# A change to a kernel

A Trainium2 kernel in raw Bass. Each change is traced through the code before it is run; then its result is given, and at the end why.

## The inputs

From the reference program:

~~~python
kernel_name = 'mk_seq_postln_d2_jaxref_r8_15b184'
~~~

The reference program's inputs, by name, type and shape:

~~~text
L0_attn_x: float32 [4, 1024, 128]
L0_attn_Wqkv: float32 [384, 128]
L0_attn_Wout: float32 [128, 128]
L0_ffn_Wg: float32 [8, 128]
L0_ffn_W1: float32 [8, 256, 128]
L0_ffn_W2: float32 [8, 256, 128]
L0_ffn_W3: float32 [8, 128, 256]
L1_attn_w_qkv: float32 [384, 128]
L1_attn_w_out: float32 [128, 128]
L1_attn_b_out: float32 [128]
L1_ffn_rW1: float32 [128, 256]
L1_ffn_rb1: float32 [256]
L1_ffn_rW2: float32 [256, 4]
L1_ffn_rb2: float32 [4]
L1_ffn_We1: float32 [4, 128, 512]
L1_ffn_be1: float32 [4, 512]
L1_ffn_We2: float32 [4, 512, 128]
L1_ffn_be2: float32 [4, 128]
~~~

## The kernel

This version passes the check below. Parts that the changes do not touch are left out, as marked.

~~~python
from contextlib import ExitStack
import numpy as np
import concourse.bass as bass
from concourse import mybir
ALU = mybir.AluOpType
ACT = mybir.ActivationFunctionType
AXX = mybir.AxisListType.X
F32 = mybir.dt.float32
F32R = mybir.dt.float32r
U32 = mybir.dt.uint32
P = 128
B, T, D, H = 4, 1024, 128, 16
DK = D // H
NTOK = B * T
CH = 512
TPC = CH // P
CPB = T // CH
KT = T // P
NT = NTOK // P
HG = 4
G = H // HG
NG = B * G
SLOT = 32
E0, F0 = 8, 256
E1, F1 = 4, 512
NH = E0 * F0 // P
assert NH == E1 * F1 // P
SCALE = float(DK) ** -0.5
CLIP = 10.0
EPS = 1e-5
NS = 2
NP = 4
AHEAD = 2
CP = 6
PAIRS = KT * HG
PAIRS_STEP = 2
SB = 3
PAIR_HEADS = (2, 0, 3, 1)
ROWS = 2 * SLOT
class Causal:
    HEADS = (0, 2, 1, 3)
    LEAD = 3
    NORM_PREV, DIVIDE_PREV, SAVE_PREV = 2, 4, 0
    SAVE_0, NORM_0, DIVIDE_0 = 4, 6, 8
    def __init__(self, sem):
        self.n = 0
        pieces = []
        for qc in range(CPB):
            d = qc * TPC
            for kt in range(d):
                pieces += [("full", [(qc, kt, j, 0, CH)]) for j in self.HEADS]
            pieces += [("first", [(qc, d, j, 0, CH)]) for j in self.HEADS]
            pieces += [("edges", [(qc, d + 3, j, 0, P), (qc, d + 1, j, P, 3 * P)]) for j in self.HEADS]
            pieces += [("twins", [(qc, d + 2, j, 0, 2 * P), (qc, d + 2, j + 1, 2 * P, 2 * P)]) for j in (0, 2)]
        self.slots = [pieces[k:k + 3] for k in range(0, len(pieces), 3)]
        self.N = len(self.slots)
        assert len(pieces) == 3 * self.N and self.N % 2 == 0 and self.N % CP == 0
        self.last_kt = [qc * TPC + 2 for qc in range(CPB)]
        self.where, ends = {}, {}
        for n, slot in enumerate(self.slots):
            for bk, (_, parts) in enumerate(slot):
                for qc, kt, j, off, w in parts:
                    self.where[qc, kt, j] = n, bk, off, CH - w, w
                    ends[qc, kt] = n
        last = {(qc, kt): (kt == self.last_kt[qc], kt) for qc, kt in ends}
        self.blocks_at = [sorted((b for b in ends if ends[b] == n), key=lambda b: (b[0], last[b]))
                          for n in range(self.N)]
        self.V = len(ends)
        self.first_chunk = sum(b[0] == 0 for b in ends)
        self.clips = []
        for slot in self.slots:
            runs = []
            for bk, (kind, _) in enumerate(slot):
                if runs and runs[-1][0] == kind:
                    runs[-1][2] += 1
                else:
                    runs.append([kind, bk, 1])
            self.clips.append(runs)
        self.loads = 4 * HG
        self.stacks_loaded = [sem(f"l0_stacks_loaded{p}") for p in range(2)]
        self.zeroed = sem("l0_zeroed")
        self.v_staged = sem("l0_v_staged")
        self.scores_ready = sem("l0_scores_ready")
        self.exp_done = sem("l0_exp_done")
        self.clip_done = sem("l0_clip_done")
        self.pv_done = sem("l0_pv_done")
        self.o_saved = sem("l0_o_saved")
        self.spare_ready = sem("l0_spare_ready")
        self.spare_free = sem("l0_spare_free")
        self.chain = sem("l0_chain")
        self.normed = sem("l0_normed")
    def order_of(self, n):
        out = []
        for k in range(2):
            for bk, (_, parts) in enumerate(self.slots[n]):
                for qc, kt, j, off, w in parts[k:k + 1]:
                    out.append((bk, j, kt, (qc + 1) * CH - w, w, off))
        return out
    def read_by(self, n):
        k = n if n >= 0 else n + self.N
        return sum(len(b) for b in self.blocks_at[:k + 2]) - (0 if n >= 0 else self.V)
    def values_before(self, i):
        return self.V * i
class Full:
    FIRST = PAIRS - 2 * PAIRS_STEP
    TURN_STEPS = (9, 1)
    NORM_0, NORM_PREV = 10, 2
    def __init__(self, sem):
        self.n = 1
        self.steps = [(qc, kt, qc * CH, CH, kt == KT - 1) for qc in range(CPB) for kt in range(KT)]
        self.S = len(self.steps)
        assert self.S % NP == 0 and self.S * PAIRS_STEP == PAIRS
        self.last = [s for s, x in enumerate(self.steps) if x[4]]
        self.E = HG * self.S
        self.gap = HG * (self.last[0] + 1)
        self.zeroed = sem("l1_zeroed")
        self.loads = 1 + HG
        self.stacks_loaded = [sem(f"l1_stacks_loaded{p}") for p in range(2)]
        self.v_staged = sem("l1_v_staged")
        self.ring_ready = sem("l1_ring_ready")
        self.ring_free = sem("l1_ring_free")
        self.negmax_ready = [sem(f"l1_negmax_ready{h}") for h in range(CPB)]
        self.aug_kept = [sem(f"l1_aug_kept{h}") for h in range(CPB)]
        self.aug_loaded = [[sem(f"l1_aug_loaded{p}{h}") for h in range(CPB)] for p in range(2)]
        self.scores_ready = sem("l1_scores_ready")
        self.exp_done = sem("l1_exp_done")
        self.pv_done = sem("l1_pv_done")
        self.o_saved = sem("l1_o_saved")
        self.chain = sem("l1_chain")
        self.normed = sem("l1_normed")
    def values_before(self, i):
        return NP + self.S * i
    def ring_base(self, i):
        if isinstance(i, int) and i == 0:
            return self.FIRST
        return (PAIRS + 2) * i + self.FIRST - 1
    def ring_slot(self, i, k):
        return (self.FIRST + k) % 2 if isinstance(i, int) and i == 0 else (self.FIRST - 1 + k) % 2
    def score_bank(self, e):
        return (e + (e >= self.gap)) % SB
    def score_room(self, e):
        n = e + (e >= self.gap)
        skipped = sum(g in (n - 2, n - 1) for g in (-1, self.gap))
        return e - 2 + skipped
    def pairs_at(self, s, nxt):
        first = PAIRS_STEP * (s - 2)
        if first < 0:
            return [(0, first + k + PAIRS) for k in range(PAIRS_STEP)]
        return [(1, first + k) for k in range(PAIRS_STEP)] if nxt else []
class Chain:
    def __init__(self, eng, sem):
        self.eng, self.sem, self.base, self.n = eng, sem, 0, 0
    def at(self, base):
        self.base, self.n = base, 0
    def link(self, ins, apart=None):
        self.n += 1
        ins.then_inc(self.sem, 1)
        self.eng.wait_ge(self.sem, self.base + self.n)
        if apart is not None:
            self.eng.sem_inc(apart, 1)
def build_program(nc, d, out):
    with ExitStack() as ctx:
        def sb(name, shape, dt=F32):
            return ctx.enter_context(nc.sbuf_tensor(name, shape, dt))
        def sem(name):
            return ctx.enter_context(nc.semaphore(name))
        with ExitStack() as overlay:
            bank = [overlay.enter_context(nc.psum_tensor(f"bank{i}", [P, CH], F32)) for i in range(4)]
            pair = [overlay.enter_context(nc.psum_tensor(f"hid_pair{i}", [P, 2, CH], F32)) for i in range(2)]
            hbank = [pair[0][:, 0, :], pair[0][:, 1, :], pair[1][:, 0, :], pair[1][:, 1, :]]
        with ExitStack() as overlay:
            causal_o = overlay.enter_context(nc.psum_tensor("causal_o", [P, CH], F32))
            spare = overlay.enter_context(nc.psum_tensor("spare", [P, CH], F32))
            triple = [overlay.enter_context(nc.psum_tensor(f"triple{i}", [P, 3, CH], F32)) for i in range(2)]
        with ExitStack() as overlay:
            sbank = [overlay.enter_context(nc.psum_tensor(f"score{i}", [P, CH], F32)) for i in range(SB)]
            full_o = overlay.enter_context(nc.psum_tensor("full_o", [P, CH], F32))
            ring = [overlay.enter_context(nc.psum_tensor(f"max_pair{i}", [P, 2, CH], F32)) for i in range(2)]
        ident = sb("ident", [P, P])
# ... lines 180 to 194 left out
        x_tm = sb("x_tm", [P, NT, D])
# ... lines 196 to 210 left out
        with ExitStack() as overlay:
            def osb(name, shape, dt=F32):
                return overlay.enter_context(nc.sbuf_tensor(name, shape, dt))
# ... lines 214 to 222 left out
            with ExitStack() as layer_only:
                cprobs = [layer_only.enter_context(nc.sbuf_tensor(f"cprobs{k}", [P, 3, CH], F32)) for k in range(CP)]
            with ExitStack() as layer_only:
                probs = [layer_only.enter_context(nc.sbuf_tensor(f"probs{k}", [P, HG, CH], F32)) for k in range(NP)]
        with ExitStack() as overlay:
# ... lines 228 to 247 left out
            expert_raw = osb("expert_raw", [2 * E0, E0, P])
            with ExitStack() as layer_only:
                rope_a = layer_only.enter_context(nc.sbuf_tensor("rope_a", [P, T], F32))
                rope_b = layer_only.enter_context(nc.sbuf_tensor("rope_b", [P, T], F32))
                rot = [layer_only.enter_context(nc.sbuf_tensor(f"rot{i}", [P, CH], F32)) for i in range(4)]
            with ExitStack() as layer_only:
                rh = layer_only.enter_context(nc.sbuf_tensor("rh", [P, 2, CH], F32))
                we2 = layer_only.enter_context(nc.sbuf_tensor("we2", [P, NH, P], F32))
        q_scr0 = nc.dram_tensor("q_scr0", [B, 2, P, T], F32, kind="Internal").ap()
        k_scr0 = nc.dram_tensor("k_scr0", [B, 2, P, T], F32, kind="Internal").ap()
        q_scr1 = nc.dram_tensor("q_scr1", [B, H, SLOT, T], F32, kind="Internal").ap()
        k_scr1 = nc.dram_tensor("k_scr1", [B, H, 3 * DK + 2, T], F32, kind="Internal").ap()
        aug_scr = nc.dram_tensor("aug_scr", [2, CPB, P, SLOT], F32, kind="Internal").ap()
        const_loaded = sem("const_loaded")
        w_loaded = sem("w_loaded")
        raw_loaded = [sem(f"raw_loaded{k}") for k in range(2)]
        we2_loaded = sem("we2_loaded")
        rope_loaded = sem("rope_loaded")
        rows_ready = sem("rows_ready")
# ... lines 267 to 270 left out
        FILLS = 1
# ... lines 272 to 276 left out
        class Stage:
            def __init__(self, n):
                self.x_turned = sem(f"st{n}_x_turned")
                self.xt_ready = sem(f"st{n}_xt_ready")
                self.qkv_ready = sem(f"st{n}_qkv_ready")
                self.halves_hi = sem(f"st{n}_halves_hi")
                self.halves_lo = sem(f"st{n}_halves_lo")
                self.v_saved = sem(f"st{n}_v_saved")
                self.stored = sem(f"st{n}_stored")
                self.done = sem(f"st{n}_done")
                if n == 0:
                    self.x_in = [sem(f"st0_x_in{p}") for p in range(2)]
                    self.pair_stored = [sem(f"st0_pair_stored{p}") for p in range(2)]
                    return
                self.norm = sem(f"st{n}_norm")
                self.o_in = sem(f"st{n}_o_in")
                self.o_turned = sem(f"st{n}_o_turned")
                self.ot_ready = sem(f"st{n}_ot_ready")
                self.o_proj = sem(f"st{n}_o_proj")
                self.router_in = sem(f"st{n}_router_in")
                self.gate_pre = sem(f"st{n}_gate_pre")
                self.gate_exp = sem(f"st{n}_gate_exp")
                self.gates = sem(f"st{n}_gates")
                self.gates_turned = sem(f"st{n}_gates_turned")
                self.gate_t = sem(f"st{n}_gate_t")
                self.gbc_ready = sem(f"st{n}_gbc_ready")
                self.gbc_saved = sem(f"st{n}_gbc_saved")
                self.h_ready = sem(f"st{n}_h_ready")
                self.x_upper = sem(f"st{n}_x_upper")
                self.x_lower = sem(f"st{n}_x_lower")
                self.router_h = sem(f"st{n}_router_h")
                self.s_done = sem(f"st{n}_s_done")
                self.hid_ready = sem(f"st{n}_hid_ready")
                self.y_done = sem(f"st{n}_y_done")
                self.y_saved = sem(f"st{n}_y_saved")
                self.y_turned = sem(f"st{n}_y_turned")
                self.stats = sem(f"st{n}_stats")
                self.rstd = sem(f"st{n}_rstd")
                self.stats2 = sem(f"st{n}_stats2")
                self.rstd2 = sem(f"st{n}_rstd2")
                self.norm2 = sem(f"st{n}_norm2")
                self.chain = sem(f"st{n}_chain")
                self.back_chain = sem(f"st{n}_back_chain")
                self.pool_chain = sem(f"st{n}_pool_chain")
                if n == 1:
                    self.u_done = sem("st1_u_done")
                    self.x_kept = sem("st1_x_kept")
                    self.rot_done = sem("st1_rot_done")
                    self.rot_sum = sem("st1_rot_sum")
                    self.qk_ready = sem("st1_qk_ready")
                    self.v_ready = sem("st1_v_ready")
                    self.xt2_turned = sem("st1_xt2_turned")
                    self.xt2_ready = sem("st1_xt2_ready")
                else:
                    self.rh_ready = sem("st2_rh_ready")
        stages = [Stage(n) for n in range(3)]
        block = ctx.enter_context(nc.Block())
        FIRST = [(ident, "ident"), (w_qkv0, "w_qkv0")]
        CONSTS = [(bound, "bound"), (iota8, "iota8"), (w_o[0], "w_o0"), (w_o[1], "w_o1"), (expert_raw, "expert_row")]
        WEIGHTS = [(w_qkv1, "w_qkv1"), (wg, "wg"), (w3, "w3"), (rw1, "rw1"), (rb1, "rb1"), (rw2, "rw2"),
                   (be1, "be1"), (be2, "be2")]
        ALL_CONSTS = 16 * len(CONSTS)
        ALL_W = 16 * (len(WEIGHTS) + 3)
        x_tiles = d["x"].rearrange("(t p) c -> p t c", p=P)
        out_tiles = out.rearrange("(t p) c -> p t c", p=P)
        def bg(i):
            return i // G, i % G
        def rows_of(j):
            r = ROWS * (j * SLOT // ROWS)
            return r, slice(r, r + ROWS)
        def pe_norm(pe, L, chunk, job):
            pe.wait_ge(L.o_saved, chunk + 1)
            if not isinstance(job, int) or job > 0:
                pe.wait_ge(L.spare_free, job)
            for t in range(TPC):
                last = nc.tensor.transpose(spare[:, t * P:(t + 1) * P], o_sb[:, t * P:(t + 1) * P], ident[:, :])
            last.then_inc(L.spare_ready, 1)
        def pe_slot_scores(pe, L, i, p, n):
            if n == 0:
                pe.wait_ge(L.stacks_loaded[p], 16 * L.loads * (i // 2 + 1))
            if not isinstance(i, int) or i > 0 or n >= 2:
                pe.wait_ge(L.exp_done, L.N * i + n - 1)
            for bk, j, kt, q0, w, off in L.order_of(n):
                r, rows = rows_of(j)
                last = nc.tensor.matmul(triple[n % 2][:, bk, off:off + w], k_st[p][rows, j, kt * P:(kt + 1) * P],
                                        q_st[p][rows, q0:q0 + w], start=True, stop=True, tile_position=(r, 0))
            last.then_inc(L.scores_ready, 1)
        def pe_slot_values(pe, L, i, p, n):
            for k, (qc, kt) in enumerate(L.blocks_at[n]):
# ... lines 366 to 390 left out
        def pe_causal(pe, L):
            for n in range(L.LEAD):
                pe_slot_scores(pe, L, 0, 0, n)
            pe_round(pe, L, 0, 0, False, True)
            with pe.Fori(0, NG // 2 - 1) as u:
                pe_round(pe, L, 2 * u + 1, 1, True, True)
                pe_round(pe, L, 2 * u + 2, 0, True, True)
            pe_round(pe, L, NG - 1, 1, True, False)
            pe_norm(pe, L, CPB * NG - 1, 2 * NG - 1)
        def act_slot(act, L, i, n):
            if not isinstance(i, int) or i > 0 or n >= CP:
                act.wait_ge(L.pv_done, L.V * i + L.read_by(n - CP))
            act.wait_ge(L.scores_ready, L.N * i + n + 1)
            nc.scalar.activation(cprobs[n % CP][:, :, :], triple[n % 2][:, :, :], ACT.Exp,
                                 scale=SCALE).then_inc(L.exp_done, 1)
        def act_causal(act, L):
            for n in range(L.N):
                act_slot(act, L, 0, n)
            with act.Fori(1, NG) as i:
                for n in range(L.N):
                    act_slot(act, L, i, n)
# ... lines 412 to 432 left out
        def dve_divide(turned, tile, g):
            c = dve_chain[0]
            t4 = turned.rearrange("p (t j c) -> p t j c", t=TPC, j=HG)
            dst = o_tm[:, bass.ds(tile, TPC), bass.ds(g * HG * DK, HG * DK)].rearrange("p t (j c) -> p t j c", c=DK)
            c.link(nc.vector.reciprocal(o_rcp[:, :, :], t4[:, :, :, DK]))
            c.link(nc.vector.tensor_tensor(dst, t4[:, :, :, 0:DK],
                                           o_rcp[:, :, :, None].broadcast_to([P, TPC, HG, DK]), ALU.mult))
        def dve_norm(dve, L, job, tile, g):
            dve.wait_ge(L.spare_ready, job + 1)
            dve_divide(spare[:, :], tile, g)
            dve.sem_inc(L.spare_free, 1)
            dve.sem_inc(L.normed, 1)
        def dve_save_o(dve, L, chunk, blocks):
            dve.wait_ge(L.pv_done, blocks)
            if not isinstance(chunk, int) or chunk > 0:
                dve.wait_ge(L.spare_ready, chunk)
            nc.vector.tensor_copy(o_sb[:, :], causal_o[:, :]).then_inc(L.o_saved, 1)
# ... lines 450 to 462 left out
        def dve_fill_values(dve, L):
            for p in range(2):
                nc.vector.memset(v_st[p][:, :, :, :], 0.0).then_inc(fills, 1)
            dve.wait_ge(fills, FILLS + 4 * L.n + 2)
            for p in range(2):
                nc.vector.memset(v_st[p][:, :, :, DK:DK + 1], 1.0).then_inc(fills, 1)
        def dve_causal(dve, L):
            c = dve_chain[0] = Chain(dve, L.chain)
            dve_round(dve, L, 0, False)
            with dve.Fori(1, NG) as i:
                c.at(4 * i - 2)
                dve_round(dve, L, i, True)
                assert c.n == 4
            c.at(4 * NG - 2)
            dve_save_o(dve, L, CPB * NG - 1, L.V * NG)
            dve_norm(dve, L, 2 * NG - 1, (B - 1) * KT + TPC, G - 1)
        def pool_stage_v(pool, L, i, p):
            b, g = bg(i)
            src = v_all[:, bass.ds(b * KT, KT), bass.ds(g * HG * DK, HG * DK)].rearrange("p t (j c) -> p t j c", c=DK)
            nc.gpsimd.tensor_copy(v_st[p][:, :, :, 0:DK], src).then_inc(L.v_staged, 1)
        def pool_first_values(pool, L):
            pool.wait_ge(fills, FILLS + 4 * (L.n + 1))
            for p in range(2):
                pool_stage_v(pool, L, p, p)
        def pool_next_values(pool, L):
            with pool.Fori(0, NG // 2 - 1) as u:
                for p in range(2):
                    pool.wait_ge(L.pv_done, L.values_before(2 * u + p + 1))
                    pool_stage_v(pool, L, 2 * u + p + 2, p)
        def pool_causal(pool, L):
            for p in range(2):
                nc.gpsimd.memset(k_st[p][:, :, :].bitcast(F32), 0.0).then_inc(L.zeroed, 1)
            nc.gpsimd.memset(pad_rows[:, :], 0.0).then_inc(pads_set, 1)
            pool.wait_ge(stages[0].v_saved, 2 + CPB)
            pool_first_values(pool, L)
            pool.wait_ge(stages[0].v_saved, 2 * B + 2)
            pool.wait_ge(pads_stored, 16 * DK)
            nc.gpsimd.memset(pad_rows[:, :], 1.0).then_inc(pads_set, 1)
            pool_next_values(pool, L)
        def sp_load_causal(sp, L, i, p, heads=range(HG)):
            b, g = bg(i)
            for j in heads:
                def halves(scr, first, n):
                    return scr[bass.ds(b, 1), first:first + n, bass.ds(g * HG * DK + j * DK, DK), :].rearrange(
                        "b t c n -> (b t) c n")
                r = SLOT * j
                for t in range(2):
                    rt = slice(r + 2 * DK * t, r + 2 * DK * (t + 1))
                    sp.dma_start(k_st[p][rt, j, :].bitcast(F32), halves(k_scr0, 0, 2)).then_inc(L.stacks_loaded[p], 16)
                    sp.dma_start(q_st[p][rt, :].bitcast(F32),
                                 halves(q_scr0, t, 1).broadcast_to([2, DK, T])).then_inc(L.stacks_loaded[p], 16)
        def sp_store_pads(sp):
            sp.wait_ge(pads_set, 1)
            for c in range(3 * DK, SLOT):
                sp.dma_start(q_scr1[:, :, c, :].rearrange("b h n -> (b h) n"),
                             pad_rows[:, :]).then_inc(pads_stored, 16)
            sp.wait_ge(pads_set, 2)
            for c in range(3 * DK, 3 * DK + 2):
                sp.dma_start(k_scr1[:, :, c, :].rearrange("b h n -> (b h) n"),
                             pad_rows[:, :]).then_inc(pads_stored, 16)
        def sp_causal(sp, L):
            sp_store_pads(sp)
            for t, name in WEIGHTS:
                sp.dma_start(t[tuple(slice(None) for _ in t.shape)], d[name]).then_inc(w_loaded, 16)
            sp.dma_start(x_tm[:, :, :], x_tiles).then_inc(w_loaded, 16)
            sp.dma_start(b_o1[:, :], d["b_o1"].broadcast_to([P, D])).then_inc(w_loaded, 16)
            sp.dma_start(rb2[:, :], d["rb2"].broadcast_to([P, E1])).then_inc(w_loaded, 16)
            with sp.Fori(0, NG // 2 - 1) as u:
                for k in range(2):
                    i = 2 * u + 2 + k
                    sp.wait_ge(L.scores_ready, L.N * (i - 1))
                    sp_load_causal(sp, L, i, k)
            sp.wait_ge(pads_stored, 16 * (DK + 2))
        def pe_half_pair(pe, L, i, p, m, half, pos, slot):
            if half == 0 and (not isinstance(pos, int) or pos > 1):
                pe.wait_ge(L.ring_free, pos - 1)
            qt, j = m // HG, PAIR_HEADS[m % HG]
            r, rows = rows_of(j)
            ins = nc.tensor.matmul(ring[slot][:, half, :], q_st[p][rows, qt * P:(qt + 1) * P],
                                   k_st[p][rows, j, half * CH:(half + 1) * CH], start=True, stop=True,
                                   tile_position=(r, 0))
            if half == 1:
                ins.then_inc(L.ring_ready, 1)
        def pe_full_norm(pe, L, chunk, pos, slot):
            pe.wait_ge(L.o_saved, chunk + 1)
            pe.wait_ge(L.ring_free, pos - 1)
            for t in range(TPC):
                last = nc.tensor.transpose(ring[slot][:, 0, t * P:(t + 1) * P], o_sb[:, t * P:(t + 1) * P],
                                           ident[:, :])
            last.then_inc(L.ring_ready, 1)
        def pe_score(pe, L, i, p, e):
            s, j = e // HG, e % HG
            qc, kt, q0, w, _ = L.steps[s]
            if j == 0 and kt == 0:
                pe.wait_ge(L.aug_loaded[p][qc], 16 * 2 * (i // 2 + 1))
            if not isinstance(i, int) or i > 0 or L.score_room(e) > 0:
                pe.wait_ge(L.exp_done, L.E * i + L.score_room(e))
            r, rows = rows_of(j)
            nc.tensor.matmul(sbank[L.score_bank(e)][:, :], k_st[p][rows, j, kt * P:(kt + 1) * P],
                             q_st[p][rows, q0:q0 + w], start=True, stop=True,
                             tile_position=(r, 0)).then_inc(L.scores_ready, 1)
        def pe_full_values(pe, L, i, p, s):
            qc, kt, q0, w, last_step = L.steps[s]
# ... lines 566 to 575 left out
        def pe_full_round(pe, L, i, p, prev, nxt):
            k = 0
            base = L.ring_base(i)
            for s in range(L.S):
# ... lines 580 to 582 left out
                for j in range(HG):
                    if ahead:
                        pe_score(pe, L, ahead[0], ahead[1], HG * ahead[2] + j)
                    if pairs:
                        up, m = pairs[j // 2]
                        if up and m == 0 and j == 0:
                            pe.wait_ge(L.stacks_loaded[1 - p], 16 * L.loads * ((i + 1) // 2 + 1))
                        pe_half_pair(pe, L, i + up, (1 - p) if up else p, m, j % 2, base + k, L.ring_slot(i, k))
                        k += j % 2
# ... lines 592 to 599 left out
        def pe_full(pe, L):
            pe.wait_ge(L.stacks_loaded[0], 16 * L.loads)
            for m in range(L.FIRST):
                for half in range(CPB):
# ... lines 604 to 612 left out
        def act_full_exp(act, L, i, s):
            act.wait_ge(L.pv_done, i * L.S + s + 1)
            for j in range(HG):
                e = HG * s + j
                act.wait_ge(L.scores_ready, L.E * i + e + 1)
                nc.scalar.activation(probs[s % NP][:, j, :], sbank[L.score_bank(e)][:, :], ACT.Exp,
                                     scale=SCALE).then_inc(L.exp_done, 1)
        def norm_turned(L, i, qc, prev, nxt):
            before = L.NORM_PREV if qc == 0 else L.NORM_0
            pairs = sum(len(L.pairs_at(s, nxt)) for s in range(before + 1))
            return L.ring_base(i) + pairs + (1 if qc == 0 else prev) + (qc == 1)
        def act_save_o(act, L, i, qc, s, prev, nxt):
            act.wait_ge(L.pv_done, NP + i * L.S + s + 1)
            if qc == 1 or prev:
                act.wait_ge(L.ring_ready, norm_turned(L, i, qc, prev, nxt))
            nc.scalar.activation(o_sb[:, :], full_o[:, :], ACT.Copy).then_inc(L.o_saved, 1)
        def act_full_round(act, L, i, prev, nxt):
            for s, (qc, kt, q0, w, last_step) in enumerate(L.steps):
                to = s + AHEAD
                if to < L.S:
                    act_full_exp(act, L, i, to)
                elif nxt:
                    act_full_exp(act, L, i + 1, to - L.S)
                if last_step:
                    act_save_o(act, L, i, qc, s, prev, nxt)
        def act_full(act, L):
            for s in range(AHEAD):
                act_full_exp(act, L, 0, s)
            act_full_round(act, L, 0, False, True)
            with act.Fori(0, NG // 2 - 1) as u:
                act_full_round(act, L, 2 * u + 1, True, True)
                act_full_round(act, L, 2 * u + 2, True, True)
            act_full_round(act, L, NG - 1, True, False)
        def dve_pair(dve, L, m, pos, slot):
            qt, j = m // HG, PAIR_HEADS[m % HG]
            dve.wait_ge(L.ring_ready, pos + 1)
            nc.vector.tensor_reduce(negmax[:, qt // TPC, j, qt % TPC:qt % TPC + 1],
                                    ring[slot][:, :, :].rearrange("p a n -> p (a n)"), AXX, ALU.max,
                                    negate=True).then_inc(L.ring_free, 1)
# ... lines 652 to 662 left out
        def dve_full_norm(dve, L, tile, g, pos, slot):
            dve.wait_ge(L.ring_ready, pos + 1)
            dve_divide(ring[slot][:, 0, :], tile, g)
            dve.sem_inc(L.ring_free, 1)
            dve.sem_inc(L.normed, 1)
# ... lines 668 to 685 left out
        def full_links(prev, nxt):
            return 2 * (1 + nxt) + 2 * (1 + prev)
# ... lines 688 to 705 left out
        def pool_full(pool, L):
            for p in range(2):
                nc.gpsimd.memset(k_st[p][:, :, :].bitcast(F32), 0.0).then_inc(L.zeroed, 1)
            pool_first_values(pool, L)
            pool_next_values(pool, L)
        def sp_load_full(sp, L, i, p):
            b, g = bg(i)
            for j in range(HG):
                r = SLOT * j
                sp.dma_start(k_st[p][r:r + 3 * DK + 2, j, :].bitcast(F32),
                             k_scr1[bass.ds(b, 1), bass.ds(g * HG + j, 1), :, :].rearrange("b h c n -> (b h) c n")
                             ).then_inc(L.stacks_loaded[p], 16)
            sp.dma_start(q_st[p][:, :].bitcast(F32),
                         q_scr1[bass.ds(b, 1), bass.ds(g * HG, HG), :, :].rearrange("b h c n -> (b h) c n")
                         ).then_inc(L.stacks_loaded[p], 16)
        def sp_load_aug(sp, L, i, p, half):
            sp.wait_ge(L.negmax_ready[half], i + 1)
            sp.dma_start(aug_scr[p, half, :, :], negmax_t[:, half, :]).then_inc(L.aug_kept[half], 16)
            sp.wait_ge(L.aug_kept[half], 16 * (i + 1))
            kept = aug_scr[p, half, :, :].rearrange("(x h j t) n -> h j t x n", x=P // SLOT, h=2, j=HG)
            for k in range(2):
                r = 3 * DK + k
                sp.dma_start(q_st[p][r:r + SLOT * (HG - 1) + 1:SLOT, half * CH:(half + 1) * CH].bitcast(F32),
                             kept[k]).then_inc(L.aug_loaded[p][half], 16)
        def sp_full(sp, L):
# ... lines 731 to 736 left out
            with sp.Fori(0, NG // 2 - 1) as u:
                for k in range(2):
                    i = 2 * u + 2 + k
                    sp.wait_ge(L.scores_ready, L.E * (i - 1))
                    sp_load_full(sp, L, i, k)
                    sp_load_aug(sp, L, i - 1, 1 - k, 1)
                    sp_load_aug(sp, L, i, k, 0)
            sp_load_aug(sp, L, NG - 1, 1, 1)
        def pe_turn_tiles(dst, src):
            for t in range(TPC):
                last = nc.tensor.transpose(dst[:, t * P:(t + 1) * P], src[:, t, :], ident[:, :])
            return last
        def pe_qkv(st, w, x, par):
            for a in range(2):
                nc.tensor.matmul(hbank[2 * par + a], w[:, a, :], x[:, :], start=True, stop=True)
            for t in range(TPC):
                last = nc.tensor.matmul(bank[par][:, t * P:(t + 1) * P], x[:, t * P:(t + 1) * P], w[:, 2, :],
                                        start=True, stop=True)
            last.then_inc(st.qkv_ready, 1)
        def sp_store_halves(sp, st, c, b, hh):
            sp.wait_ge(st.halves_lo, 2 * (c + 1))
            sp.wait_ge(st.halves_hi, 2 * (c + 1))
            for a, scr, order in ((0, q_scr1, "hhl"), (1, k_scr1, "hlh")):
                for t, what in enumerate(order):
                    src = qk_hi[a] if what == "h" else qk_lo[a]
                    dst = scr[bass.ds(b, 1), :, DK * t:DK * (t + 1), hh * CH:(hh + 1) * CH].rearrange(
                        "b h c n -> (b h) c n")
                    sp.dma_start(dst, src[:, :]).then_inc(st.stored, 16)
        STORES = 6 * 16
        def sp_store_pair(sp, st, c, b, hh):
            sp.wait_ge(st.halves_lo, 2 * (c + 1))
            sp.wait_ge(st.halves_hi, 2 * (c + 1))
            for a, scr in ((0, q_scr0), (1, k_scr0)):
                for t, half in enumerate((qk_hi, qk_lo)):
                    dst = scr[bass.ds(b, 1), t, :, hh * CH:(hh + 1) * CH].rearrange("b c n -> (b c) n")
                    sp.dma_start(dst, half[2 * hh + a][:, :]).then_inc(st.pair_stored[hh], 16)
        PAIR = 4 * 16
        class Beside:
            pass
        plan = [Beside(), Beside()]
        for pl, steps in ((plan[0], (1, 3, 4, 5, 6, 7, 8, 9, 10, 11, None, 12, 13, 14)),
                          (plan[1], (1, 2, None, None, None, None, 2, 4, 6, 8, 10, 11, 12, 14))):
            (pl.y_turn, pl.norm2, pl.x2_turn, pl.q, pl.k, pl.v,
             pl.o_turn, pl.o_proj, pl.norm, pl.x_turn, pl.hidden, pl.router, pl.weigh, pl.g_turn) = steps
        SPC = NH
        n_exp = [E0, E1]
        h_banks, h_lead = [2, 4], [1, 2]
        def wait_used(eng, signal, count):
            if not isinstance(count, int) or count > 0:
                eng.wait_ge(signal, count)
        def slice_of(n):
            return slice(n * P, (n + 1) * P)
# ... lines 789 to 799 left out
        def pe_gate_rows(pe, st, c, e, layer):
            if e == 0:
                pe.wait_ge(st.gate_t, c + 1)
            pe.wait_ge(st.gbc_saved, c * n_exp[layer] + e + 1)
            nc.tensor.matmul(bank[1][:, :], expert_row[:, e, :], gate_t[:, :], start=True,
                             stop=True).then_inc(st.gbc_ready, 1)
        def pe_beside(pe, st, n, back, front, par, layer):
            pl = plan[layer]
            if back is not None:
# ... lines 809 to 813 left out
                if n == pl.x2_turn:
                    pe.wait_ge(st.norm2, back + 1)
                    pe_turn_tiles(bank[2], x_out).then_inc(st.xt2_turned, 1)
                for k, at in enumerate((pl.q, pl.k)):
                    if n == at:
# ... lines 819 to 831 left out
            if front is not None:
                if n == pl.o_turn:
                    pe.wait_ge(st.o_in, front + 1)
                    pe_turn_tiles(bank[3], os_).then_inc(st.o_turned, 1)
                if n == pl.o_proj:
                    pe.wait_ge(st.ot_ready, front + 1)
# ... lines 838 to 843 left out
                if n == pl.x_turn:
                    pe.wait_ge(st.norm, front + 1)
                    pe_turn_tiles(bank[3], xs[par]).then_inc(st.x_turned, 1)
                if n == pl.hidden:
                    pe.wait_ge(st.xt_ready, front + 1)
# ... lines 849 to 893 left out
        def pe_end(pe, st, layer):
            pe.wait_ge(rows_ready, 1)
            for n in range(SPC):
                pe_beside(pe, st, n, None, 0, 0, layer)
            pe.wait_ge(w_lower, 2 if layer == 0 else 3)
            if layer == 1:
                pe.wait_ge(we2_loaded, 16)
# ... lines 901 to 909 left out
        def act_beside(act, st, n, back, front, par, layer):
# ... lines 911 to 921 left out
            if front is not None:
# ... lines 923 to 925 left out
                if n == pl.x_turn:
                    act.wait_ge(st.x_turned, front + 1)
                    nc.scalar.activation(xt[0][:, :], bank[3][:, :], ACT.Copy).then_inc(st.xt_ready, 1)
                    nc.scalar.activation(x_hi[par][:, :], bank[3][:, :], ACT.Copy).then_inc(st.x_upper, 1)
# ... lines 930 to 945 left out
        def act_gate_rows(act, st, c, e, layer):
            act.wait_ge(st.gbc_ready, c * n_exp[layer] + e + 1)
            wait_used(act, st.hid_ready, c * SPC + (e - 1) * (SPC // n_exp[layer]))
            nc.scalar.activation(gate_bc[e % 2][:, :], bank[1][:, :], ACT.Copy).then_inc(st.gbc_saved, 1)
# ... lines 950 to 965 left out
        def act_end(act, st, layer):
            for n in range(SPC):
                act_beside(act, st, n, None, 0, 0, layer)
                if n == plan[layer].o_turn:
                    for k in range(2 if layer == 0 else 1):
                        act.wait_ge(raw_loaded[k], 16 * (layer + 1) if k == 0 else 16)
                        nc.scalar.activation(w_hi[k][:, :], w_raw[k][:, :], ACT.Copy).then_inc(w_upper, 1)
            act_chunk(act, st, 0, 0, None, 1, layer)
# ... lines 974 to 979 left out
        def dve_stats(c_, x, k, signal):
            for t in range(TPC):
                ins = nc.vector.bn_stats(st6[:, k, t, :], x[:, t, :])
            c_.link(ins, apart)
            for t in range(TPC):
                ins = nc.vector.bn_aggr(mv[:, k, t, :], st6[:, k, t, :])
            ins.then_inc(signal, 1)
        def dve_normalise(x, o, k):
            for t in range(TPC):
                ins = nc.vector.tensor_scalar(o[:, t, :], x[:, t, :], mv[:, k, t, 0:1], rstd[:, k, t:t + 1],
                                              ALU.subtract, ALU.mult)
            return ins
# ... lines 992 to 1005 left out
        def dve_best(ch):
            for t in range(TPC):
                ins = nc.vector.max(mx8[:, t, :], sc8[:, t, :])
            ch.link(ins, apart)
            for t in range(TPC):
                ins = nc.vector.max_index(ix8[:, t, :], mx8[:, t, :], sc8[:, t, :])
            ch.link(ins)
            ch.link(nc.vector.tensor_copy(ixf[:, :, :], ix8[:, :, :]))
# ... lines 1014 to 1037 left out
        def dve_beside(dve, st, n, back, front, par, layer):
# ... lines 1039 to 1075 left out
            if front is not None:
                if n == pl.o_turn - 1:
                    nc.vector.tensor_copy(os_[:, :, :], o_tm[:, bass.ds(front * TPC, TPC), :]).then_inc(st.o_in, 1)
                if n == pl.o_proj:
                    fc.at(front * FRONT_LINKS[layer] + layer)
# ... lines 1081 to 1088 left out
                if n == pl.norm:
                    dve.wait_ge(st.rstd, front + 1)
                    dve_normalise(res[0], xs[par], 0).then_inc(st.norm, 1)
                if n == pl.x_turn:
                    dve.wait_ge(st.x_upper, front + 1)
# ... lines 1094 to 1102 left out
        BACK_LINKS = 2
        FRONT_LINKS = [13, 16]
# ... lines 1105 to 1145 left out
        def pool_rstd(pool, pc, wait, sig, k, val):
            pool.wait_ge(wait, val)
            pool.sem_inc(apart_pool, 1)
            pc.link(nc.gpsimd.tensor_scalar(rstd[:, k, :], mv[:, k, :, 1], EPS, None, ALU.add))
            nc.gpsimd.tensor_tensor(rstd[:, k, :], rstd[:, k, :], mhalf[:, :], ALU.pow).then_inc(sig, 1)
        def pool_back(pool, pc, st, c, layer):
            pool_rstd(pool, pc, st.stats2, st.rstd2, 1, c + 1)
            if layer == 0:
                for a in range(2):
                    pool.wait_ge(st.rot_done, 2 * c + a + 1)
                    nc.gpsimd.tensor_tensor(rot[2 * a][:, :], rot[2 * a][:, :], rot[2 * a + 1][:, :],
                                            ALU.add).then_inc(st.rot_sum, 1)
        def pool_end(pool, st, layer):
            pc = Chain(pool, st.pool_chain)
            for c in range(2):
                pool_rstd(pool, pc, st.stats, st.rstd, 0, c + 1)
            with pool.Fori(0, 2 * B - 2) as c:
                pc.at(2 + 2 * c)
                pool_back(pool, pc, st, c, layer)
                pool_rstd(pool, pc, st.stats, st.rstd, 0, c + 3)
            for c in (2 * B - 2, 2 * B - 1):
                pc.at(2 + 2 * (2 * B - 2) + c - (2 * B - 2))
                pool_back(pool, pc, st, c, layer)
        @block.sync
        def _(sp):
            def load_x(c):
                sp.dma_start(xs[c % 2][:, :, :], x_tiles[:, bass.ds(c * TPC, TPC), :]).then_inc(st.x_in[c % 2], 16)
            st = stages[0]
            for t, name in FIRST:
                sp.dma_start(t[tuple(slice(None) for _ in t.shape)], d[name]).then_inc(first_loaded, 16)
            load_x(0)
            load_x(1)
            for t, name in CONSTS:
                sp.dma_start(t[tuple(slice(None) for _ in t.shape)], d[name]).then_inc(const_loaded, 16)
            for b in range(B):
                for hh in range(2):
                    c = 2 * b + hh
                    sp_store_pair(sp, st, c, b, hh)
                    if b < B - 1:
                        sp.wait_ge(st.x_turned, c + 1)
                        sp.dma_start(xs[hh][:, :, :],
                                     x_tiles[:, bass.ds((c + 2) * TPC, TPC), :]).then_inc(st.x_in[hh], 16)
                    if 2 <= c < 6:
                        i = (c - 2) // 2
                        if c == 2:
                            for k in range(2):
                                sp.wait_ge(st.pair_stored[k], PAIR * 2)
                        sp.wait_ge(layers[0].zeroed, i + 1)
                        sp_load_causal(sp, layers[0], i, i, (0, 1) if c % 2 == 0 else (2, 3))
            for hh in range(2):
                sp.wait_ge(st.pair_stored[hh], PAIR * (B + 1))
            sp_causal(sp, layers[0])
            sp.wait_ge(layers[0].normed, CPB * NG)
            for k, name in enumerate(("w1", "w2")):
                sp.dma_start(w_raw[k][:, :], d[name]).then_inc(raw_loaded[k], 16)
            sp.dma_start(rope_a[:, :], d["rope_a"]).then_inc(rope_loaded, 16)
            sp.dma_start(rope_b[:, :], d["rope_b"]).then_inc(rope_loaded, 16)
            st = stages[1]
            with sp.Fori(0, B) as b:
                for hh in range(2):
                    c = 2 * b + hh
                    sp_store_halves(sp, st, c, b, hh)
                    sp.wait_ge(st.stored, STORES * (c + 1))
                    sp.wait_ge(st.v_saved, c + 1)
                    sp.wait_ge(st.x_kept, c + 1)
                    sp.sem_inc(st.done, 1)
            sp_full(sp, layers[1])
            sp.wait_ge(layers[1].normed, CPB * NG)
            sp.dma_start(w_raw[0][:, :], d["we1"]).then_inc(raw_loaded[0], 16)
            sp.dma_start(we2[:, :, :], d["we2"]).then_inc(we2_loaded, 16)
            st = stages[2]
            with sp.Fori(0, 2 * B) as c:
                sp.wait_ge(st.norm2, c + 1)
                sp.dma_start(out_tiles[:, bass.ds(c * TPC, TPC), :], x_out[:, :, :]).then_inc(st.stored, 16)
                sp.wait_ge(st.stored, 16 * (c + 1))
                sp.sem_inc(st.done, 1)
        @block.gpsimd
        def _(pool):
            nc.gpsimd.memset(mhalf[:, :], -0.5).then_inc(fills, 1)
            pool_causal(pool, layers[0])
            pool_end(pool, stages[1], 0)
            pool.wait_ge(stages[1].done, 2 * B + 1)
            pool_full(pool, layers[1])
            pool_end(pool, stages[2], 1)
        @block.scalar
        def _(act):
            st = stages[0]
            with act.Fori(0, B) as u:
                for par in range(2):
                    c = 2 * u + par
                    act.wait_ge(st.x_turned, c + 1)
                    nc.scalar.activation(xt[par][:, :], bank[3 - par][:, :], ACT.Copy).then_inc(st.xt_ready, 1)
                    act.wait_ge(st.qkv_ready, c + 1)
                    act.wait_ge(st.pair_stored[par], PAIR * (u + 1))
                    for a in range(2):
                        nc.scalar.activation(qk_hi[2 * par + a][:, :].bitcast(F32R), hbank[2 * par + a],
                                             ACT.Copy).then_inc(st.halves_hi, 1)
            act.wait_ge(const_loaded, ALL_CONSTS)
            nc.scalar.activation(expert_row[:, :, :], expert_raw[:, :, :], ACT.Copy).then_inc(rows_ready, 1)
            act_causal(act, layers[0])
            act.wait_ge(w_loaded, ALL_W)
            act_end(act, stages[1], 0)
            act.wait_ge(stages[1].done, 2 * B + 1)
            act_full(act, layers[1])
            act_end(act, stages[2], 1)
        @block.vector
        def _(dve):
            dve.sem_inc(layers[1].pv_done, NP)
            for layer, st in enumerate(stages[1:]):
                dve.sem_inc(st.s_done, h_banks[layer])
                dve.sem_inc(st.gbc_saved, 1)
                dve.sem_inc(st.y_saved, 1)
                dve.sem_inc(st.done, 1)
            dve.sem_inc(stages[1].u_done, NS)
            for par in range(2):
                dve.sem_inc(stages[0].pair_stored[par], PAIR)
            dve.sem_inc(stages[0].v_saved, 2)
            dve_fill_values(dve, layers[0])
            st = stages[0]
            with dve.Fori(0, B) as u:
                for par in range(2):
                    c = 2 * u + par
                    dve.wait_ge(st.qkv_ready, c + 1)
                    for a in range(2):
                        dve.wait_ge(st.halves_hi, 2 * c + a + 1)
                        nc.vector.tensor_tensor(qk_lo[2 * par + a][:, :].bitcast(F32R), hbank[2 * par + a],
                                                qk_hi[2 * par + a][:, :], ALU.subtract).then_inc(st.halves_lo, 1)
                    nc.vector.tensor_copy(v_all[:, bass.ds(c * TPC, TPC), :],
                                          bank[par][:, :].rearrange("p (t c) -> p t c", c=D)).then_inc(st.v_saved, 1)
            dve.wait_ge(const_loaded, ALL_CONSTS)
            dve_causal(dve, layers[0])
            dve.wait_ge(w_loaded, ALL_W)
            dve.wait_ge(layers[0].normed, CPB * NG)
            dve_end(dve, stages[1], 0)
            dve.wait_ge(stages[1].done, 2 * B + 1)
            dve_full(dve, layers[1])
            dve.wait_ge(layers[1].normed, CPB * NG)
            dve_end(dve, stages[2], 1)
        @block.tensor
        def _(pe):
            pe.wait_ge(first_loaded, 16 * len(FIRST))
            st = stages[0]
            with pe.Fori(0, B) as u:
                for par in range(2):
                    c = 2 * u + par
                    pe.wait_ge(st.x_in[par], 16 * (u + 1))
                    pe_turn_tiles(bank[3 - par], xs[par]).then_inc(st.x_turned, 1)
                    pe.wait_ge(st.xt_ready, c + 1)
                    pe.wait_ge(st.v_saved, c + 1)
                    pe_qkv(st, w_qkv0, xt[par], par)
            pe.wait_ge(st.v_saved, 2 * B + 2)
            pe.wait_ge(const_loaded, ALL_CONSTS)
            pe_causal(pe, layers[0])
            pe.wait_ge(w_loaded, ALL_W)
            pe_end(pe, stages[1], 0)
            pe.wait_ge(stages[1].done, 2 * B + 1)
            pe_full(pe, layers[1])
            pe_end(pe, stages[2], 1)
_IN_NAMES = ["x", "ident", "bound", "expert_row", "iota8", "w_qkv0", "w_qkv1", "w_o0", "w_o1", "rope_a",
             "rope_b", "b_o1", "wg", "w1", "w2", "w3", "rw1", "rb1", "rw2", "rb2", "we1", "be1", "we2", "be2"]
def _layout(i):
# ... lines 1307 to 1315 left out
    o["iota8"] = np.tile(np.arange(E0, dtype=f), (P, 1))
# ... lines 1317 to 1325 left out
    o["rope_a"] = c(np.tile(np.concatenate([cos, sin]), (H, 1)))
    o["rope_b"] = c(np.tile(np.concatenate([-sin, cos]), (H, 1)))
# ... lines 1328 to 1344 left out
def kernel(**inputs):
    import concourse.bacc as _bacc
    from concourse.bass_utils import run_bass_kernel_spmd as _run
    nc = _bacc.Bacc("TRN2", target_bir_lowering=False, num_devices=1)
    arrays = {f"in_{k}": v for k, v in _layout(inputs).items()}
    aps = {k: nc.dram_tensor(f"in_{k}", arrays[f"in_{k}"].shape, F32, kind="ExternalInput").ap() for k in _IN_NAMES}
    out = nc.dram_tensor("out_dram", (NTOK, D), F32, kind="ExternalOutput").ap()
    build_program(nc, aps, out)
    r = _run(nc, [arrays], core_ids=[0])
    return np.asarray(r.results[0]["out_dram"]).reshape(B, T, D)
~~~

## The check

Each version is built for the chip and then run in the instruction-level simulator with its race detector on. The run must end, and the outputs must be finite and agree with the reference within bounds. A version can fail by a data race, a semaphore race, a deadlock, NaN or inf, wrong values, a read of memory that it has not written, or a refusal by the build. The simulator fills memory that was never written with NaN and refuses most reads of bytes that still belong to an earlier tile.

## Change 1, to the kernel above

~~~diff
--- before.py
+++ after.py
@@ -39,9 +39,9 @@
 ROWS = 2 * SLOT
 class Causal:
     HEADS = (0, 2, 1, 3)
-    LEAD = 3
-    NORM_PREV, DIVIDE_PREV, SAVE_PREV = 2, 4, 0
-    SAVE_0, NORM_0, DIVIDE_0 = 4, 6, 8
+    LEAD = 4
+    NORM_PREV, DIVIDE_PREV, SAVE_PREV = 2, 5, 1
+    SAVE_0, NORM_0, DIVIDE_0 = 5, 6, 9
     def __init__(self, sem):
         self.n = 0
         pieces = []
@@ -76,7 +76,7 @@
                 else:
                     runs.append([kind, bk, 1])
             self.clips.append(runs)
-        self.loads = 4 * HG
+        self.loads = 3 * HG
         self.stacks_loaded = [sem(f"l0_stacks_loaded{p}") for p in range(2)]
         self.zeroed = sem("l0_zeroed")
         self.v_staged = sem("l0_v_staged")
@@ -254,7 +254,7 @@
                 rh = layer_only.enter_context(nc.sbuf_tensor("rh", [P, 2, CH], F32))
                 we2 = layer_only.enter_context(nc.sbuf_tensor("we2", [P, NH, P], F32))
         q_scr0 = nc.dram_tensor("q_scr0", [B, 2, P, T], F32, kind="Internal").ap()
-        k_scr0 = nc.dram_tensor("k_scr0", [B, 2, P, T], F32, kind="Internal").ap()
+        k_scr0 = nc.dram_tensor("k_scr0", [B, H, 2, DK, T], F32, kind="Internal").ap()
         q_scr1 = nc.dram_tensor("q_scr1", [B, H, SLOT, T], F32, kind="Internal").ap()
         k_scr1 = nc.dram_tensor("k_scr1", [B, H, 3 * DK + 2, T], F32, kind="Internal").ap()
         aug_scr = nc.dram_tensor("aug_scr", [2, CPB, P, SLOT], F32, kind="Internal").ap()
@@ -285,7 +285,7 @@
                 self.stored = sem(f"st{n}_stored")
                 self.done = sem(f"st{n}_done")
                 if n == 0:
-                    self.x_in = [sem(f"st0_x_in{p}") for p in range(2)]
+                    self.x_in = sem("st0_x_in")
                     self.pair_stored = [sem(f"st0_pair_stored{p}") for p in range(2)]
                     return
                 self.norm = sem(f"st{n}_norm")
@@ -336,7 +336,7 @@
         WEIGHTS = [(w_qkv1, "w_qkv1"), (wg, "wg"), (w3, "w3"), (rw1, "rw1"), (rb1, "rb1"), (rw2, "rw2"),
                    (be1, "be1"), (be2, "be2")]
         ALL_CONSTS = 16 * len(CONSTS)
-        ALL_W = 16 * (len(WEIGHTS) + 3)
+        ALL_W = 16 * (len(WEIGHTS) + 2)
         x_tiles = d["x"].rearrange("(t p) c -> p t c", p=P)
         out_tiles = out.rearrange("(t p) c -> p t c", p=P)
         def bg(i):
@@ -502,15 +502,15 @@
         def sp_load_causal(sp, L, i, p, heads=range(HG)):
             b, g = bg(i)
             for j in heads:
-                def halves(scr, first, n):
-                    return scr[bass.ds(b, 1), first:first + n, bass.ds(g * HG * DK + j * DK, DK), :].rearrange(
-                        "b t c n -> (b t) c n")
-                r = SLOT * j
+                keys = k_scr0[bass.ds(b, 1), bass.ds(g * HG + j, 1), :, :, :].rearrange("b h t c n -> (b h) (t c) n")
+                sp.dma_start(k_st[p][SLOT * j:SLOT * (j + 1), j, :].bitcast(F32),
+                             keys.broadcast_to([2, 2 * DK, T])).then_inc(L.stacks_loaded[p], 16)
+                at = bass.ds(g * HG * DK + j * DK, DK)
                 for t in range(2):
-                    rt = slice(r + 2 * DK * t, r + 2 * DK * (t + 1))
-                    sp.dma_start(k_st[p][rt, j, :].bitcast(F32), halves(k_scr0, 0, 2)).then_inc(L.stacks_loaded[p], 16)
-                    sp.dma_start(q_st[p][rt, :].bitcast(F32),
-                                 halves(q_scr0, t, 1).broadcast_to([2, DK, T])).then_inc(L.stacks_loaded[p], 16)
+                    queries = q_scr0[bass.ds(b, 1), t:t + 1, at, :].rearrange("b t c n -> (b t) c n")
+                    r = SLOT * j + 2 * DK * t
+                    sp.dma_start(q_st[p][r:r + 2 * DK, :].bitcast(F32),
+                                 queries.broadcast_to([2, DK, T])).then_inc(L.stacks_loaded[p], 16)
         def sp_store_pads(sp):
             sp.wait_ge(pads_set, 1)
             for c in range(3 * DK, SLOT):
@@ -521,13 +521,16 @@
                 sp.dma_start(k_scr1[:, :, c, :].rearrange("b h n -> (b h) n"),
                              pad_rows[:, :]).then_inc(pads_stored, 16)
         def sp_causal(sp, L):
+            sp.wait_ge(L.scores_ready, L.N)
+            sp_load_causal(sp, L, 2, 0)
             sp_store_pads(sp)
+            sp.wait_ge(L.scores_ready, 2 * L.N)
+            sp_load_causal(sp, L, 3, 1)
             for t, name in WEIGHTS:
                 sp.dma_start(t[tuple(slice(None) for _ in t.shape)], d[name]).then_inc(w_loaded, 16)
-            sp.dma_start(x_tm[:, :, :], x_tiles).then_inc(w_loaded, 16)
             sp.dma_start(b_o1[:, :], d["b_o1"].broadcast_to([P, D])).then_inc(w_loaded, 16)
             sp.dma_start(rb2[:, :], d["rb2"].broadcast_to([P, E1])).then_inc(w_loaded, 16)
-            with sp.Fori(0, NG // 2 - 1) as u:
+            with sp.Fori(1, NG // 2 - 1) as u:
                 for k in range(2):
                     i = 2 * u + 2 + k
                     sp.wait_ge(L.scores_ready, L.N * (i - 1))
@@ -766,9 +769,10 @@
         def sp_store_pair(sp, st, c, b, hh):
             sp.wait_ge(st.halves_lo, 2 * (c + 1))
             sp.wait_ge(st.halves_hi, 2 * (c + 1))
-            for a, scr in ((0, q_scr0), (1, k_scr0)):
+            for a in range(2):
                 for t, half in enumerate((qk_hi, qk_lo)):
-                    dst = scr[bass.ds(b, 1), t, :, hh * CH:(hh + 1) * CH].rearrange("b c n -> (b c) n")
+                    n = slice(hh * CH, (hh + 1) * CH)
+                    dst = q_scr0[b, t, :, n] if a == 0 else k_scr0[b, :, t, :, n]
                     sp.dma_start(dst, half[2 * hh + a][:, :]).then_inc(st.pair_stored[hh], 16)
         PAIR = 4 * 16
         class Beside:
@@ -1169,22 +1173,19 @@
         @block.sync
         def _(sp):
             def load_x(c):
-                sp.dma_start(xs[c % 2][:, :, :], x_tiles[:, bass.ds(c * TPC, TPC), :]).then_inc(st.x_in[c % 2], 16)
+                tiles = slice(c * TPC, (c + 1) * TPC)
+                sp.dma_start(x_tm[:, tiles, :], x_tiles[:, tiles, :]).then_inc(st.x_in, 16)
             st = stages[0]
             for t, name in FIRST:
                 sp.dma_start(t[tuple(slice(None) for _ in t.shape)], d[name]).then_inc(first_loaded, 16)
-            load_x(0)
-            load_x(1)
+            for c in range(2 * B):
+                load_x(c)
             for t, name in CONSTS:
                 sp.dma_start(t[tuple(slice(None) for _ in t.shape)], d[name]).then_inc(const_loaded, 16)
             for b in range(B):
                 for hh in range(2):
                     c = 2 * b + hh
                     sp_store_pair(sp, st, c, b, hh)
-                    if b < B - 1:
-                        sp.wait_ge(st.x_turned, c + 1)
-                        sp.dma_start(xs[hh][:, :, :],
-                                     x_tiles[:, bass.ds((c + 2) * TPC, TPC), :]).then_inc(st.x_in[hh], 16)
                     if 2 <= c < 6:
                         i = (c - 2) // 2
                         if c == 2:
@@ -1288,8 +1289,11 @@
             with pe.Fori(0, B) as u:
                 for par in range(2):
                     c = 2 * u + par
-                    pe.wait_ge(st.x_in[par], 16 * (u + 1))
-                    pe_turn_tiles(bank[3 - par], xs[par]).then_inc(st.x_turned, 1)
+                    pe.wait_ge(st.x_in, 16 * (c + 1))
+                    for t in range(TPC):
+                        last = nc.tensor.transpose(bank[3 - par][:, t * P:(t + 1) * P], x_tm[:, bass.ds(c * TPC + t, 1), :],
+                                                   ident[:, :])
+                    last.then_inc(st.x_turned, 1)
                     pe.wait_ge(st.xt_ready, c + 1)
                     pe.wait_ge(st.v_saved, c + 1)
                     pe_qkv(st, w_qkv0, xt[par], par)
~~~

### Trace

1. The diff, hunk by hunk.
- `Causal`: `LEAD` 3→4, `DIVIDE_PREV` 4→5, `SAVE_PREV` 0→1, `SAVE_0` 4→5, `DIVIDE_0` 8→9. Touches the order of `triple`, `causal_o`, `o_sb`, `spare`.
- `loads` 4*HG→3*HG: the count awaited on `stacks_loaded[p]`.
- `k_scr0` becomes [B, H, 2, DK, T].
- `x_in`: two semaphores become one.
- `ALL_W`: one DMA fewer on `w_loaded`.
- `sp_load_causal`: one key DMA and two query DMAs per head.
- `sp_causal`: jobs 2 and 3 are hoisted, the x_tm load is removed, the loop starts at 1.
- `sp_store_pair`: new destinations.
- sync block: all eight x loads go into `x_tm` up front; the refill with its `x_turned` wait is removed.
- tensor block: waits on `x_in` and transposes from `x_tm`.

2. Slot geometry for `LEAD`. For qc=0, d=0 there are 4+4+2 = 10 pieces; for qc=1, d=4 there are 16+10 = 26. The total is 36, so N = 12, which is even and divisible by CP = 6. Chunk 0 ends in slot 3. Does a lead of 4 overrun two `triple` buffers? Slot n waits `exp_done` at N*i+n-1, so exps 0..n-2 are finished before `triple[n % 2]` is rewritten. That wait does not depend on `LEAD`.

3. Can a lead of 4 deadlock against six `cprobs`? Exp n waits for `read_by(n-6)`, the blocks ending in slots 0..n-5. Score n+4 needs exp n+2, hence values only through slot n-3. Supposing the round issues score n+4 beside values n (`pe_round` is partly left out), those values come earlier on PE. No cycle shows here.

4. Do the moved saves and divides agree with PE? Chunk 0 completes with values of slot 3. A DVE save around slot 5 needs exps through about 5, which need values only through slot 0. `dve_save_o` waits `pv_done` and `spare_ready`; the norms remain at 2 and 6 and the divides at 5 and 9, so each divide lies after its transpose. `dve_round` is partly left out, so its exact positions are not visible. The printed waits give no failure.

5. Key layout. Before, rows of head j received hi 8, lo 8, twice. Now `keys` is [1, 16, T] from `(t c)`: strides DK*T and T merge because t has step DK*T and c has step T with eight entries. Broadcast to [2, 16, T] fills 32 rows: hi, lo, hi, lo, the same. Queries remain hi, hi, lo, lo. Each head now issues 1+2 = 3 DMAs, 12 per job, matching `3 * HG`; job 0 as two halves of two heads gives 6+6 = 12.

6. Is the store's shape legal? `k_scr0[b, :, t, :, n]` is [16, 8, 512] against `half` [128, 512]: equal element counts, row h*8+c to head h, channel c. `sp_load_aug` already pairs a 2-D SBUF view with a 4-D DRAM view of equal count. `b` is a Python int in that loop. Bytes written cover all of `k_scr0`: heads 16, halves 2, columns by hh.

7. Hoisted jobs. Job 2 reuses p=0 after `scores_ready` ≥ 12 (job 0's scores completed); job 3 reuses p=1 after 24. The loop begins at u=1, with i=4 waiting 36, and ends with u=6, i=15 waiting 168. No job is skipped or doubled. Both batch-0 jobs have their scratch stored: SP waits `pair_stored` at PAIR*(B+1) before `sp_causal`.

8. Does waiting for 12 scores before `sp_store_pads` hang Pool? Pool stages values for jobs 0 and 1 in `pool_first_values` before waiting `pads_stored` ≥ 128. Thus job 0 can run; SP then issues 8 pad stores (128), Pool sets `pads_set` to 2 and goes on. Job 1 also has its values, so 24 scores are reachable. This closes.

9. `w_loaded`: 8 WEIGHTS plus `b_o1` and `rb2` gives 10 DMAs, so `16 * (len(WEIGHTS) + 2)` = 160 is exact, and it is awaited only in full. Later readers of `x_tm` come after the PE waits and `qkv_ready`, so the removed load leaves no unwritten bytes.

10. The transpose operand `x_tm[:, bass.ds(c * TPC + t, 1), :]` is [128, 1, 128], with 128 partitions from dim 0 and 128 fp32 elements per partition. It is legal as an access pattern; whether the builder minds the unit dim cannot be decided from the printed lines. The removed refill wait on `x_turned` is not needed for overwriting, since every chunk has its own tiles.

11. `x_in` counts. SP issues `load_x(0)` to `load_x(7)` with no wait between them, each `.then_inc(st.x_in, 16)`. PE's first trip waits 16, a middle trip c=3 waits 64, the last c=7 waits 128. Does 16 mean load 0 has landed? The Trainium skill's page on DMA says the 16 is made of separate increments from engines that finish independently, and that two DMAs in flight on one semaphore let a threshold be met by the later one's early completions. Here up to eight are in flight. For c=0, 15 increments from load 0 and one from load 1 already give 16 while one engine's eight partitions of `x_tm[:, 0:4, :]` are still missing.

12. Does anything close that? Sharing the SP queue does not: the same page says completion is not FIFO per issuing engine. `first_loaded` concerns only ident and w_qkv0. No other PE wait before the transpose refers to these loads. The old form had one semaphore per parity, and the refill for `x_in[hh]` was issued only after `x_turned` ≥ c+1, so each semaphore had one load in flight. Both protections are gone. Only the last wait, at 128, is sound.

13. Weighing. The layout, counts, lead and hoisting hold on the printed lines. The fault is `pe.wait_ge(st.x_in, 16 * (c + 1))`, a partial threshold that increments of different DMAs can meet, encountered at PE's first x wait. The unguarded read of `x_tm` is its consequence, so a semaphore race is the expected first report, ahead of a data race; the remaining doubt is whether the detector treats loads of one queue as ordered.

Verdict before the run: it fails with a semaphore race (chance of passing: 17 in 100).

### Result

The version was refused by the build.

~~~text
AssertionError: a register-held lhsT / LDWEIGHTS address is not supported with float32 operands
  line 1356, in kernel: build_program(nc, aps, out)
  line 1285, in build_program: @block.tensor
  line 1294, in _: last = nc.tensor.transpose(bank[3 - par][:, t * P:(t + 1) * P], x_tm[:, bass.ds(c * TPC + t, 1), :],
~~~

## Trying a fix

The message refuses a register-held lhsT address with float32 operands, at line 1294, the transpose. Its source is the stationary operand. `with pe.Fori(0, B) as u` makes `u` a register value, hence `c` and the offset in `x_tm[:, bass.ds(c * TPC + t, 1), :]`; the old `xs[par]` had a fixed address. The new transpose line set this off. A repair must supply constant addresses: four trips can be unrolled in Python, which keeps the direct reads of `x_tm` and adds no copy. Step 11's fault is also real: eight loads share `x_in`, and `16 * (c + 1)` is below the total until the last. Load 0 gets its own semaphore; loads 1 to 7 share another, awaited only at their full 112.

~~~diff
--- before.py
+++ after.py
@@ -286,5 +286,5 @@
                 self.done = sem(f"st{n}_done")
                 if n == 0:
-                    self.x_in = sem("st0_x_in")
+                    self.x_in = [sem(f"st0_x_in{k}") for k in range(2)]
                     self.pair_stored = [sem(f"st0_pair_stored{p}") for p in range(2)]
                     return
@@ -1175,5 +1175,5 @@
             def load_x(c):
                 tiles = slice(c * TPC, (c + 1) * TPC)
-                sp.dma_start(x_tm[:, tiles, :], x_tiles[:, tiles, :]).then_inc(st.x_in, 16)
+                sp.dma_start(x_tm[:, tiles, :], x_tiles[:, tiles, :]).then_inc(st.x_in[min(c, 1)], 16)
             st = stages[0]
             for t, name in FIRST:
@@ -1287,10 +1287,10 @@
             pe.wait_ge(first_loaded, 16 * len(FIRST))
             st = stages[0]
-            with pe.Fori(0, B) as u:
+            for u in range(B):
                 for par in range(2):
                     c = 2 * u + par
-                    pe.wait_ge(st.x_in, 16 * (c + 1))
+                    pe.wait_ge(st.x_in[min(c, 1)], 16 if c == 0 else 16 * (2 * B - 1))
                     for t in range(TPC):
-                        last = nc.tensor.transpose(bank[3 - par][:, t * P:(t + 1) * P], x_tm[:, bass.ds(c * TPC + t, 1), :],
+                        last = nc.tensor.transpose(bank[3 - par][:, t * P:(t + 1) * P], x_tm[:, c * TPC + t, :],
                                                    ident[:, :])
                     last.then_inc(st.x_turned, 1)
~~~

With `u` a Python int, every transpose source is a fixed two-dimensional tile, and both `x_in` waits demand the whole count of their semaphore: 16 for one load, 112 for seven. Two semaphores are what the kernel had before. The handshakes of the other engines see the same counts. The remaining risk lies in what the refusal hid: the lead of four with the moved saves in partly unprinted rounds, and the new scratch layout. The traced arithmetic favours a pass. Chance of passing: 82 in 100.

The patched version passed the check.

The pass confirms that fixed source addresses remove the refusal, and that the lead, layout and counts hold in the check; the patched version was not run on a chip. The patch cures the refusal. The two-semaphore split was not run alone, so its need is argued, not proven. It gives up an overlap: the transposes of chunk 1 now wait for all of loads 1 to 7.

## Why change 1 failed

The deciding rule comes from the builder's message: a float32 stationary operand of TensorE needs an address fixed at build time. In `nc.tensor.transpose(out, in_, identity)` the data takes that place. Before the change `xs[par]`, with `par` from a Python `range`, met the rule even inside `pe.Fori`. The unit dimension that the patch also drops is not what the message names.

On a chip. The build refuses this version, so no program exists and nothing reaches a chip.

The trace in hindsight. Step 10 went wrong. It counted partitions and elements, called the pattern legal and doubted only the unit dimension. It did not ask whether `c` was a number or a register under `pe.Fori`.

The printed code gave a hint. The old stage 0 transposed `xs[par]`, and `pe_causal` passes literal parities 1 and 0 inside its `Fori`, so that `k_st[p]` stays fixed. The register-indexed `bass.ds` reads of `o_tm` and `v_all` belong to vector and Pool copies. That pattern suggests the restriction without stating it.

Steps 11 and 12 hold on the partial threshold: load 1's increments are ordered neither after PE's wait for 16 nor after load 0's increments, so they race with it. The patched version waits only for the full count of each `x_in` semaphore. No run shows that fault, because the build ended first. Step 13 ranked it as the first report, although a build refusal precedes any simulation.

To carry over. When a change moves a float32 TensorE transpose or lhsT operand to a buffer indexed by a `Fori` variable, check whether its address becomes register-held; this builder refuses that before any synchronisation question is tested.
